# A change to a kernel

A Trainium2 kernel in Tile for eight cores. Each change is traced through the code before it is run; then its result is given, and at the end why.

## The inputs

From the reference program:

~~~python
kernel_name = 'mk_vit_tower_d1_tok_img1024_r4_007efb'
~~~

The reference program's inputs, by name, type and shape, before any split over the cores:

~~~text
x: bfloat16 [64, 3, 96, 96]
L0_tok_W: bfloat16 [256, 768]
L0_tok_b: bfloat16 [256]
L0_attn_g1: bfloat16 [256]
L0_attn_b1: bfloat16 [256]
L0_attn_Wa: bfloat16 [256, 256]
L0_attn_ba: bfloat16 [256]
L0_attn_Wb: bfloat16 [256, 256]
L0_attn_bb: bfloat16 [256]
L0_attn_Wc: bfloat16 [256, 256]
L0_attn_bc: bfloat16 [256]
L0_attn_g2: bfloat16 [256]
L0_attn_b2: bfloat16 [256]
L0_attn_W1: bfloat16 [256, 1024]
L0_attn_bm1: bfloat16 [1024]
L0_attn_W2: bfloat16 [1024, 256]
L0_attn_bm2: bfloat16 [256]
L0_ffn_w_q: bfloat16 [256, 2048]
L0_ffn_bn_gamma: bfloat16 [2048]
L0_ffn_bn_beta: bfloat16 [2048]
L0_ffn_keys: bfloat16 [8, 64, 2, 128]
L0_ffn_down_embed: bfloat16 [4096, 256]
L0_ffn_up_embed: bfloat16 [4096, 256]
~~~

## The kernel

This version passes the check below. Parts that the changes do not touch are left out, as marked.

~~~python
import numpy as np
import ml_dtypes
import concourse.bass as bass
from concourse import mybir
from concourse.masks import make_identity
F32 = mybir.dt.float32
BF16 = mybir.dt.bfloat16
I32 = mybir.dt.int32
I16 = mybir.dt.int16
F16 = mybir.dt.float16
ALU = mybir.AluOpType
ACT = mybir.ActivationFunctionType
AX = mybir.AxisListType
EPS = 1e-5
NHB = 8
PE, ACTE, DVE, POOL = (mybir.EngineType.PE, mybir.EngineType.Activation, mybir.EngineType.DVE, mybir.EngineType.Pool)
T = 288
TS = [128, 128, 32]
TO = [0, 128, 256]
NT = 3
HALF = [[0], [1, 2]]
HN = [128, 160]
HO = [0, 128]
D = 256
GROUPS = [list(range(8))]
def input_shard_spec():
    return {"x": (("core_a", "core_b", "hbm"), None, None, None)}
def _pos():
    d = D // 2
    w = np.power(np.float64(10000.0), 2.0 * np.arange(d) / d).astype(np.float32)
    w = w.astype(np.float64)
    return np.stack([np.sin(w), np.cos(w)], axis=1).reshape(-1).astype(np.float32)
def kernel(tc, ins, outs):
    nc = tc.nc
# ... lines 35 to 39 left out
    def nosync(later, earlier):
        tc.add_manual_dep(later.ins, earlier.ins.name,
                          mybir.DependencyInfo(mybir.DependencyClass.NoSync, mybir.DependencyReason.DATA), reason="order")
    with tc.sbuf_pool(name="cst", bufs=1) as cst, tc.sbuf_pool(name="wk", bufs=2) as wk, \
            tc.psum_pool(name="ps", bufs=4) as ps, tc.psum_pool(name="pacc", bufs=1) as pacc:
        marks = {}
        def bank(dtype=F32):
            return ps.tile([128, 512 if dtype == F32 else 1024], dtype, tag="b", name="b", bufs=5)
        ely = tc.sbuf_pool(name="ely", bufs=1)
        el = ely.__enter__()
        X = el.tile([48, 3, 16, 96], BF16, name="X")
        Wt = el.tile([128, 2, 768], BF16, name="Wt")
        rows3 = cst.tile([128, D], BF16, name="rows3")
        bm2r = cst.tile([128, D], BF16, name="bm2r")
        Vs = [cst.tile([128, 128], BF16, name="V%d" % i) for i in range(2)]
        Vs.append(cst.tile([32, 128], BF16, name="V2"))
        ident = cst.tile([128, 128], BF16, name="identt")
# ... lines 57 to 59 left out
        def ldx(c, eng):
            eng.dma_start(out=X[:, c].rearrange("k p w -> k (p w)"),
                          in_=x[:, c, :, :].rearrange("n (h p) w -> n h (p w)", p=16))
        wsrc = ins["L0_tok_W"][:, :].rearrange("(a e) k -> e a k", a=2)
        voff = {}
        rows = [0, 0, 0]
        def ldv(eng, nm, k, v):
            voff[nm] = (v, rows[v])
            eng.dma_start(out=Vs[v][rows[v]:rows[v] + k, :], in_=ins[nm][:].rearrange("(a b) -> a b", b=128))
            rows[v] += k
# ... lines 70 to 78 left out
        for nm in ("g1", "b1"):
            ldv(nc.scalar, "L0_attn_" + nm, 2, 0)
        nc.gpsimd.memset(Vs[1][:], 0.0)
        Wg = el.tile([128, 3, 2, D], BF16, name="Wg")
        for i, nm in enumerate(["a", "b", "c"]):
            nc.sync.dma_start(out=Wg[:, i], in_=ins["L0_attn_W" + nm][:, :].rearrange("(a p) e -> p a e", a=2))
        for nm in ("ba", "bb", "bc"):
# ... lines 86 to 89 left out
        W1 = el.tile([128, 2, 1024], BF16, name="W1")
        nc.sync.dma_start(out=W1[:], in_=ins["L0_attn_W1"][:, :].rearrange("(a p) e -> p a e", a=2))
        nc.gpsimd.dma_start(out=bm2r[0:1, :], in_=ins["L0_attn_bm2"][:].rearrange("(o d) -> o d", o=1))
        W2 = el.tile([128, 8, D], BF16, name="W2")
        nc.sync.dma_start(out=W2[:], in_=ins["L0_attn_W2"][:, :].rearrange("(a p) e -> p a e", a=8))
        Wq = el.tile([128, 2, 2048], BF16, name="Wq")
        nc.sync.dma_start(out=Wq[:], in_=ins["L0_ffn_w_q"][:, :].rearrange("(a p) e -> p a e", a=2))
        DT = cst.tile([128, 2, 4096], BF16, name="DT")
        for q in range(4):
            nc.sync.dma_start_transpose(out=DT[:, :, 1024 * q:1024 * q + 1024], in_=ins["L0_ffn_down_embed"][1024 * q:1024 * q + 1024, :])
        KT = cst.tile([128, 1024], BF16, name="KT")
# ... lines 101 to 103 left out
        UP = cst.tile([128, 32, D], BF16, name="UP")
        for q in range(2):
            nc.sync.dma_start(out=UP[:, 16 * q:16 * q + 16], in_=ins["L0_ffn_up_embed"][:, :].rearrange("(c p) d -> p c d", p=128)[:, 16 * q:16 * q + 16])
        zer = cst.tile([128, D], BF16, name="zer")
        nc.vector.memset(zer[:], 0.0)
        ones = cst.tile([128, 128], BF16, name="ones")
        nc.vector.memset(ones[:], 1.0)
        nhalf = cst.tile([128, 4], F32, name="nhalf")
        nc.vector.memset(nhalf[:], -0.5)
        accb = [pacc.tile([128, 512], F32, name="acc%d" % t, tag="acc%d" % t) for t in range(2)]
        acc = [accb[0][:, 0:D], accb[1][:, 0:D], accb[1][:, D:2 * D]]
        Xp = el.tile([48, 3, 6, 256], BF16, name="Xp")
        WtT = el.tile([128, 6, D], BF16, name="WtT")
        XT = el.tile([128, 6, 64, 6], BF16, name="XT")
        nc.vector.memset(XT[:, :, 48:64].rearrange("p k n w -> p k (n w)"), 0.0)
        def words(n, nm, step):
            w = cst.tile([128, n], F32, name=nm)
            nc.gpsimd.iota(w[:].bitcast(I32), pattern=[[0, n // 64], [step, 64]], base=0, channel_multiplier=0)
            return w
        KW = [[words(512, "kw%d%d" % (t, pp), 64 if pp == 0 else 1) for pp in range(2)] for t in range(2)]
        KW2 = [words(128, "kw2%d" % pp, 64 if pp == 0 else 1) for pp in range(2)]
        def hi(ap):
            return ap.bitcast(F16).rearrange("p (n two) -> p n two", two=2)[:, :, 1]
        def lo(ap):
            return ap.bitcast(I16).rearrange("p (n two) -> p n two", two=2)[:, :, 0]
        ident2 = cst.tile([128, 32], BF16, name="ident2")
# ... lines 130 to 133 left out
        mask4 = cst.tile([128, 4, 16], BF16, name="mask4")
# ... lines 135 to 137 left out
        iotaC = cst.tile([128, 32, 32], I16, name="iotaC")
        nc.gpsimd.iota(iotaC[:], pattern=[[1, 32], [0, 32]], base=0, channel_multiplier=0)
        iotaP = cst.tile([128, 128, 2], BF16, name="iotaP")
        nc.gpsimd.iota(iotaP[:], pattern=[[1, 128], [0, 2]], base=0, channel_multiplier=0, allow_small_or_imprecise_dtypes=True)
        hT = el.tile([128, 2, T], BF16, name="hT")
        yT = el.tile([128, 2, 384], BF16, name="yT")
        nc.gpsimd.memset(yT[:, :, T:384], 0.0)
        stt = [el.tile([128, 2, HN[hf]], BF16, name="stt%d" % hf) for hf in range(2)]
        h2T = el.tile([128, 2, T], BF16, name="h2T")
        gT = el.tile([128, 8, 384], BF16, name="gT")
        nc.gpsimd.memset(gT[:, :, T:384], 0.0)
        x4T = cst.tile([128, 2, T], BF16, name="x4T")
        hb = el.tile([128, NT, D], BF16, name="hb")
        VC = cst.tile([128, 3, 32], F32, name="VC")
        def col(nm, i):
            v, o = voff[nm]
            return VC[:, v, o + i:o + i + 1]
        def warm(cnt):
            for i in range(cnt):
                nc.tensor.matmul(wp[0][:, 0:D], lhsT=zer[:, 0:128], rhs=zer[:], start=True, stop=True, skip_group_check=True)
        def amm(t, o0, o1, lhsT, rhs, start=False, stop=False, m=128):
            return nc.tensor.matmul(acc[t][0:m, o0:o1], lhsT=lhsT, rhs=rhs, start=start, stop=stop, skip_group_check=True)
        class Norm:
            def __init__(self, name, hf, srcs):
                self.name, self.hf, self.srcs, self.ts = name, hf, srcs, HALF[hf]
                self.mv = cst.tile([128, len(self.ts), 2], F32, name="%smv%d" % (name, hf))
                self.xc = el.tile([128, len(self.ts), D], BF16, name="%sxc%d" % (name, hf))
            def bn(self, i):
                self.st = wk.tile([128, 6], F32, name="bnst", tag="bnst", bufs=3)
                nc.vector.bn_stats(self.st[:], self.srcs[self.ts[i]])
            def aggr(self, i):
                nc.vector.bn_aggr(self.mv[:, i, :], self.st[:])
            def stats(self):
                for i in range(len(self.ts)):
                    self.bn(i)
                    self.aggr(i)
            def rstd(self, eps, tag=""):
                k = len(self.ts)
                ve = cst.tile([128, k], F32, name="%sve%d%s" % (self.name, self.hf, tag))
                rs = cst.tile([128, k], F32, name="%srs%d%s" % (self.name, self.hf, tag))
                (nc.gpsimd if tag == "x" else nc.vector).tensor_scalar(ve[:], self.mv[:, :, 1], float(eps), None, ALU.add)
                marks[self.name + str(self.hf)] = nc.gpsimd.tensor_tensor(rs[:], ve[:], nhalf[:, 0:k], ALU.pow)
                return rs
            def center(self):
                for i, t in enumerate(self.ts):
                    nc.vector.tensor_scalar(self.xc[:, i], self.srcs[t], self.mv[:, i, 0:1], None, ALU.subtract)
            def diag(self, rs, tag=""):
                dg = el.tile([128, len(self.ts), 128], BF16, name="%sdg%d%s" % (self.name, self.hf, tag))
                for i in range(len(self.ts)):
                    nc.vector.tensor_scalar(dg[:, i], ident[:], rs[:, i:i + 1], None, ALU.mult)
                return dg
            def transp(self, dg, p=None):
                self.p = [bank() if p is None else p, bank()]
                for c in range(2):
                    for i, t in enumerate(self.ts):
                        o = TO[t] - HO[self.hf]
                        nc.tensor.matmul(self.p[c][:, o:o + TS[t]], lhsT=self.xc[:, i, c * 128:c * 128 + 128], rhs=dg[:, i, 0:TS[t]],
                                         start=True, stop=True, skip_group_check=True)
            def evac(self, dst, g=None, b=None):
                n = HN[self.hf]
                sl = slice(HO[self.hf], HO[self.hf] + n)
                if g is None:
                    nc.scalar.copy(dst[:, 0, sl], self.p[0][:, 0:n])
                    nc.vector.tensor_copy(dst[:, 1, sl], self.p[1][:, 0:n])
                else:
                    nc.scalar.activation(dst[:, 0, sl], self.p[0][:, 0:n], ACT.Identity, bias=col(b, 0), scale=col(g, 0))
                    nc.vector.tensor_scalar(dst[:, 1, sl], self.p[1][:, 0:n], col(g, 1), col(b, 1), ALU.mult, ALU.add)
        def biasmm(dst, nm, i, n):
            v, o = voff[nm]
            nc.tensor.matmul(dst, lhsT=Vs[v][:], rhs=ident[:, o + i:o + i + 1].broadcast_to((128, n)), start=True, stop=False, skip_group_check=True)
        GATES = [("a", ACT.Sigmoid, F32), ("b", ACT.Tanh, F32), ("c", ACT.Sigmoid, BF16)]
        gts = {}
        def gate(hf, gi):
            nm, fn, dt = GATES[gi]
            n = HN[hf]
            sl = slice(HO[hf], HO[hf] + n)
            p = bank()
            for ec in range(2):
                dst = p[:, ec * n:ec * n + n]
                biasmm(dst, "L0_attn_b" + nm, ec, n)
                for k in range(2):
                    nc.tensor.matmul(dst, lhsT=Wg[:, gi, k, ec * 128:ec * 128 + 128], rhs=hT[:, k, sl], start=False, stop=(k == 1), skip_group_check=True)
            g = gts[hf, gi] = el.tile([128, 2, n], dt, name="g%d%d" % (hf, gi))
            nc.scalar.activation(g[:].rearrange("p a b -> p (a b)"), p[:, 0:2 * n], fn)
        nus = {}
        def scan_in(hf):
            n = HN[hf]
            ga, gb = gts[hf, 0], gts[hf, 1]
            nu = nus[hf] = el.tile([128, 2, n], F32, name="nu%d" % hf)
            nc.vector.scalar_tensor_tensor(nu[:], ga[:], 1.0, gb[:], ALU.subtract, ALU.mult)
            for s0 in range(0, T, 36):
                if HO[hf] <= s0 < HO[hf] + n:
                    nc.vector.memset(ga[:, :, s0 - HO[hf]], 0.0)
        def scan(hf, ec):
            init = 0.0 if hf == 0 else stt[0][:, ec, HN[0] - 1:HN[0]]
            nc.vector.tensor_tensor_scan(stt[hf][:, ec], gts[hf, 0][:, ec], nus[hf][:, ec], init, ALU.mult, ALU.subtract)
        def scan_out(hf):
            nc.vector.tensor_tensor(yT[:, :, HO[hf]:HO[hf] + HN[hf]], gts[hf, 2][:], stt[hf][:], ALU.mult)
        def acc_x(hf, ln, dg):
            for i, t in enumerate(HALF[hf]):
                amm(t, 0, D, dg[:, i], ln.xc[:, i], start=(t < 2))
        def acc_y(hf):
            for t in HALF[hf]:
                for c in range(2):
                    amm(t, c * 128, c * 128 + 128, yT[:, c, TO[t]:TO[t] + 128], ident[:], stop=(c == 1))
        def acc_h(hf):
            for t in HALF[hf]:
                amm(t, 0, D, ident[:], hb[:, t])
                amm(t, 0, D, ones[:], bm2r[:])
        def mlp(hf, i):
            n = HN[hf]
            sl = slice(HO[hf], HO[hf] + n)
            per = 512 // n
            hs = range(i * per, min(8, i * per + per))
            p = bank()
            for hc in hs:
                dst = p[:, (hc - hs[0]) * n:(hc - hs[0]) * n + n]
                biasmm(dst, "L0_attn_bm1", hc, n)
                for k in range(2):
                    nc.tensor.matmul(dst, lhsT=W1[:, k, hc * 128:hc * 128 + 128], rhs=h2T[:, k, sl], start=False, stop=(k == 1), skip_group_check=True)
            nc.scalar.activation(gT[:, hs[0]:hs[-1] + 1, sl], p[:, 0:len(hs) * n].rearrange("p (h n) -> p h n", n=n), ACT.Gelu)
        def mlp2(hf, h0, h1):
            for hc in range(h0, h1):
                for t in HALF[hf]:
                    amm(t, 0, D, gT[:, hc, TO[t]:TO[t] + 128], W2[:, hc, :], stop=(hc == 7))
        qT = cst.tile([128, 16, T], BF16, name="qT")
        bst = cst.tile([128, 2, 16, 6], F32, name="bst")
        def q_mm(hf, i):
            n = HN[hf]
            sl = slice(HO[hf], HO[hf] + n)
            js = range(i * (512 // n), min(16, (i + 1) * (512 // n)))
            p = bank()
            for m, j in enumerate(js):
                for k in range(2):
                    nc.tensor.matmul(p[:, m * n:m * n + n], lhsT=Wq[:, k, j * 128:j * 128 + 128], rhs=x4T[:, k, sl],
                                     start=(k == 0), stop=(k == 1), skip_group_check=True)
            return hf, js, p
        def q_ev(q):
            hf, js, p = q
            n = HN[hf]
            sl = slice(HO[hf], HO[hf] + n)
            nc.scalar.copy(qT[:, js[0]:js[-1] + 1, sl], p[:, 0:len(js) * n].rearrange("p (h n) -> p h n", n=n))
        def q_bn(q, m0=0, m1=9):
            hf, js, p = q
            for j in js[m0:m1]:
                nc.vector.bn_stats(bst[:, hf, j, :], qT[:, j, HO[hf]:HO[hf] + HN[hf]])
        H = cst.tile([128, 32, T], BF16, name="H")
        DTv = DT[:].rearrange("d k (c p) -> d k c p", p=128)
        def h_mm(hf, i):
            n = HN[hf]
            sl = slice(HO[hf], HO[hf] + n)
            cs = range(i * (512 // n), min(32, (i + 1) * (512 // n)))
            p = bank()
            for m, c in enumerate(cs):
                for k in range(2):
                    nc.tensor.matmul(p[:, m * n:m * n + n], lhsT=DTv[:, k, c], rhs=x4T[:, k, sl],
                                     start=(k == 0), stop=(k == 1), skip_group_check=True)
            return hf, cs, p
        def h_ev(h):
            hf, cs, p = h
            n = HN[hf]
            sl = slice(HO[hf], HO[hf] + n)
            return nc.scalar.activation(H[:, cs[0]:cs[-1] + 1, sl], p[:, 0:len(cs) * n].rearrange("p (h n) -> p h n", n=n), ACT.Gelu_apprx_tanh)
        bv = bst[:].rearrange("p h j (two s) -> p h j two s", two=2)
        loc = cst.tile([128, 2, 16], F32, name="loc")
        Zs = cst.tile([128, 2, 16, 4], F32, name="Zs")
        def partial(hf):
            w = HN[hf] / 2.0
            me, m2 = bv[:, hf, :, :, 1], bv[:, hf, :, :, 2]
            z = Zs[:, :, :, 2 * hf:2 * hf + 2]
            tm = cst.tile([128, 16, 2], F32, name="tm%d" % hf)
            if hf == 0:
                nc.gpsimd.tensor_tensor(tm[:], me, me, ALU.mult)
                nc.gpsimd.tensor_scalar(z[:, 0], me, w, None, ALU.mult)
                nc.gpsimd.tensor_scalar(tm[:], tm[:], w, None, ALU.mult)
                nc.gpsimd.tensor_tensor(z[:, 1], tm[:], m2, ALU.add)
            else:
                nc.vector.tensor_tensor(tm[:], me, me, ALU.mult)
                nc.vector.tensor_scalar(z[:, 0], me, w, None, ALU.mult)
                nc.vector.scalar_tensor_tensor(z[:, 1], tm[:], w, m2, ALU.mult, ALU.add)
                nc.vector.tensor_reduce(loc[:], Zs[:], AX.X, ALU.add)
        hq = [(0, i) for i in range(8)] + [(1, i) for i in range(11)]
        hw = []
        def hmm(k=1):
            for _ in range(k):
                if hq:
                    hw.append(h_mm(*hq.pop(0)))
        def hev(k=1):
            for _ in range(k):
                if hw:
                    i = h_ev(hw.pop(0))
                    if "g11" in marks:
                        nosync(i, marks["g11"])
        fold = cst.tile([128, 192], BF16, name="fold")
        fold2 = cst.tile([128, 128], BF16, name="fold2")
        VC2 = VC[:, 2]
        with tc.manual_schedule(engines={PE, ACTE, DVE, POOL}):
# ... lines 335 to 360 left out
            hp0, hp1 = bank(), pacc.tile([128, 512], F32, name="warm", tag="warm")
            hsrc = [hp0[:, 0:D], hp1[:, 0:D], hp1[:, D:2 * D]]
            def tok(t):
                for kk in range(6):
                    nc.tensor.matmul(hsrc[t], lhsT=XTf[:, kk, TO[t]:TO[t] + 128], rhs=WtT[:, kk, :], start=(kk == 0 and t < 2), stop=False, skip_group_check=True)
                nc.tensor.matmul(hsrc[t], lhsT=ones[:], rhs=rows3[:], start=False, stop=True, skip_group_check=True)
            def vcols(v, k):
                p = bank(BF16)
                nc.tensor.transpose(p[:, 0:k], Vs[v][0:k], ident[0:k, 0:k])
                nc.scalar.copy(VC[:, v], p[:, 0:32])
            E2 = EPS * EPS / (1.0 + EPS)
            La, Lb = Norm("l1", 0, hsrc), Norm("l1", 1, hsrc)
            tok(0)
            La.stats()
            ra = La.rstd(E2, "e")
            nc.scalar.copy(hb[:, 0], hsrc[0])
            vcols(0, 128)
            La.center()
            o = voff["L0_attn_g1"][1]
            nc.vector.tensor_scalar(VC[:, 0, o:o + 2], VC[:, 0, o:o + 2], float((1.0 + EPS) ** -0.5), None, ALU.mult)
            tok(1)
            tok(2)
            da = La.diag(ra)
            La.transp(da)
            La.evac(hT, "L0_attn_g1", "L0_attn_b1")
            Lb.bn(0)
            Lb.aggr(0)
            Lb.bn(1)
            Lb.aggr(1)
            rb = Lb.rstd(E2, "e")
            ra2 = La.rstd(EPS, "x")
            rb2 = Lb.rstd(EPS, "x")
            warm(6)
            gate(0, 0)
            gate(0, 1)
            Lb.center()
            gate(0, 2)
            nc.scalar.copy(hb[:, 1], hsrc[1])
            nc.scalar.copy(hb[:, 2], hsrc[2])
            warm(8)
            db = Lb.diag(rb)
            Lb.transp(db)
            scan_in(0)
            warm(6)
            Lb.evac(hT, "L0_attn_g1", "L0_attn_b1")
            gate(1, 0)
            gate(1, 1)
            scan(0, 0)
            scan(0, 1)
            scan_out(0)
            da2 = La.diag(ra2, "x")
            db2 = Lb.diag(rb2, "x")
            warm(4)
            wp = [pacc.tile([128, 512], F32, name="warm", tag="warm")]
            acc_x(0, La, da2)
            acc_y(0)
            gate(1, 2)
            nc.scalar.preload_act_table(ACT.Gelu)
            Ma, Mb = Norm("l2", 0, acc), Norm("l2", 1, acc)
            scan_in(1)
            Ma.bn(0)
            scan(1, 0)
            Ma.aggr(0)
            ra = Ma.rstd(EPS)
            scan(1, 1)
            scan_out(1)
            warm(12)
            acc_x(1, Lb, db2)
            acc_y(1)
            vcols(1, 128)
            Ma.center()
            da = Ma.diag(ra)
            warm(4)
            Ma.transp(da)
            acc_h(0)
            Ma.evac(h2T, "L0_attn_g2", "L0_attn_b2")
            Mb.stats()
            rb = Mb.rstd(EPS)
            Mb.center()
            warm(4)
            mlp(0, 0)
            mlp(0, 1)
            mlp2(0, 0, 4)
            db = Mb.diag(rb)
            Mb.transp(db)
            Mb.evac(h2T, "L0_attn_g2", "L0_attn_b2")
            mlp2(0, 4, 8)
            mlp(1, 0)
            acc_h(1)
            Na, Nb = Norm("l3", 0, acc), Norm("l3", 1, acc)
            Na.stats()
            ra = Na.rstd(EPS)
            Na.center()
            da = Na.diag(ra)
            mlp(1, 1)
            Na.transp(da)
            Na.evac(x4T)
            mlp(1, 2)
            qa = []
            def qq(i):
                qa.append(q_mm(0, i))
                q_ev(qa[i])
            qq(0)
            mlp2(1, 0, 3)
            qq(1)
            nc.scalar.preload_act_table(ACT.Gelu_apprx_tanh)
            q_bn(qa[0])
            q_bn(qa[1])
            mlp2(1, 3, 6)
            for t in (1, 2):
                for hc in (6, 7):
                    amm(t, 0, D, gT[:, hc, TO[t]:TO[t] + 128], W2[:, hc, :], stop=(hc == 7))
            Nb.stats()
            rb = Nb.rstd(EPS)
            qq(2)
            qq(3)
            Nb.center()
            q_bn(qa[2], 0, 3)
            db = Nb.diag(rb)
            q_bn(qa[2], 3)
            q_bn(qa[3], 0, 3)
            hmm()
            hev()
            Nb.transp(db)
            Nb.evac(x4T)
            q_bn(qa[3], 3)
            qb = []
            for i in range(6):
                qb.append(q_mm(1, i))
                q_ev(qb[i])
                if i == 0:
                    partial(0)
                q_bn(qb[i])
                if i in (1, 3, 5):
                    hmm()
                    hev()
            partial(1)
            vcols(2, 32)
            nc.gpsimd.memset(fold[:], 0.0)
            nc.gpsimd.memset(fold2[:], 0.0)
            nc.gpsimd.tensor_tensor(fold[:, 64:128], ident[:, 0:64], ident[:, 64:128], ALU.add)
            nc.gpsimd.tensor_copy(fold2[:, 0:32], ident2[:])
            while 19 - len(hq) < NHB:
                hmm()
                hev()
            nc.scalar.preload_act_table(ACT.Sqrt)
            hmm(2)
            wp = [pacc.tile([128, 512], F32, name="warm", tag="warm")]
            warm(16)
        allst = cst.tile([128, 8, 32], F32, name="allst")
        tc.hold_ready_signals(GROUPS, marks["l31"].ins)
# ... lines 512 to 515 left out
        NTOT = 8.0 * T
        tot = cst.tile([128, 2, 16], F32, name="tot")
        nc.vector.tensor_reduce(tot[:].rearrange("p a b -> p (a b)"), allst[:].rearrange("p r f -> p f r"), AX.X, ALU.add)
        msq = cst.tile([128, 16], F32, name="msq")
        nc.vector.scalar_tensor_tensor(msq[:], tot[:, 0], -1.0 / (NTOT * NTOT), tot[:, 0], ALU.mult, ALU.mult)
        var = cst.tile([128, 16], F32, name="var")
        nc.vector.scalar_tensor_tensor(var[:], tot[:, 1], 1.0 / NTOT, msq[:], ALU.mult, ALU.add)
        nc.vector.tensor_scalar(var[:], var[:], 0.0, EPS, ALU.max, ALU.add)
        sd = cst.tile([128, 16], F32, name="sd")
        sq_i = nc.scalar.activation(sd[:], var[:], ACT.Sqrt)
        g11 = nc.scalar.preload_act_table(ACT.Gelu_apprx_tanh)
        nosync(g11, sq_i)
        marks["g11"] = g11
        rs = cst.tile([128, 16], F32, name="rsq")
        nc.vector.reciprocal(rs[:], sd[:])
        scl = cst.tile([128, 16], F32, name="scl")
        g0, b0 = voff["L0_ffn_bn_gamma"][1], voff["L0_ffn_bn_beta"][1]
        nc.vector.tensor_tensor(scl[:], rs[:], VC2[:, g0:g0 + 16], ALU.mult)
        KTs = cst.tile([128, 16, 64], BF16, name="KTs")
        KTv = KT[:].rearrange("d (h k p) -> d p h k", h=8, p=2)
        shf = cst.tile([128, 16], F32, name="shf")
        shb = cst.tile([128, 16], BF16, name="shb")
# ... lines 538 to 541 left out
        ely.__exit__(None, None, None)
        late = tc.sbuf_pool(name="late", bufs=1, reuse_waits="tile")
        lt = late.__enter__()
        def sim(dst, j, tsl, n):
            nc.tensor.matmul(dst, lhsT=qT[:, j, tsl], rhs=KTs[:, j, :], start=True, stop=False, skip_group_check=True)
            nc.tensor.matmul(dst, lhsT=shb[:, j:j + 1].broadcast_to((128, n)), rhs=KTv[:, j // 8, j % 8], start=False, stop=True, skip_group_check=True)
        def sims(t, fill=0):
            tsl = slice(TO[t], TO[t] + TS[t])
            kw = KW[t] if t < 2 else KW2
            if t < 2:
                for pp in range(2):
                    step = 4 if t == 0 else 8
                    for h0 in range(0, 8, step):
                        p = bank()
                        for h in range(h0, h0 + step):
                            sim(p[:, (h - h0) * 64:(h - h0) * 64 + 64], pp * 8 + h, tsl, 128)
                        nc.scalar.copy(hi(kw[pp][:, h0 * 64:(h0 + step) * 64]), p[:, 0:step * 64])
                    hmm(fill)
                    hev(fill)
            else:
                p = bank()
                for hg in range(4):
                    for pp in range(2):
                        for hh in range(2):
                            o = (pp * 2 + hh) * 64
                            sim(p[32 * hg:32 * hg + 32, o:o + 64], pp * 8 + hg * 2 + hh, tsl, 32)
                for pp in range(2):
                    nc.scalar.copy(hi(kw[pp][:]), p[:, pp * 128:pp * 128 + 128])
        def group(nh, name):
            g = dict(nh=nh)
            g["VV"] = wk.tile([128, 2, nh, 8], F32, name="VV" + name, bufs=1)
            g["S"] = wk.tile([128, nh * 28], F32, name="S" + name, bufs=1)
            g["R"] = wk.tile([128, nh * 8], F32, name="R" + name, bufs=1)
            g["P3"] = wk.tile([128, 3, nh * 8], BF16, name="P3" + name, bufs=1)
            g["PC"] = wk.tile([128, 2, nh * 8], I16, name="PC" + name, bufs=1)
            g["ex"] = wk.tile([128, nh, 8], F32, name="ex" + name, bufs=1)
            return g
        def best(t, g, o, pps=(0, 1)):
            kw = KW[t] if t < 2 else KW2
            for pp in pps:
                for h in range(8 if t < 2 else 2):
                    nc.vector.max(g["VV"][:, pp, o + h, :], kw[pp][:, h * 64:h * 64 + 64])
        def grid(g, eng, half):
            nh = g["nh"]
            dst = half(g["S"][:]).rearrange("p (h c) -> p h c", c=28)
            vx = half(g["VV"][:, 0].rearrange("p h k -> p (h k)")).rearrange("p (h k) -> p h k", k=8)
            vy = half(g["VV"][:, 1].rearrange("p h k -> p (h k)")).rearrange("p (h k) -> p h k", k=8)
            eng.tensor_tensor(dst[:, :, 0:16].rearrange("p h (a b) -> p h a b", a=2),
                              vx[:, :, 0:2].unsqueeze(3).broadcast_to((128, nh, 2, 8)),
                              vy[:, :, 0:8].unsqueeze(2).broadcast_to((128, nh, 2, 8)), ALU.add)
            eng.tensor_tensor(dst[:, :, 16:28].rearrange("p h (a b) -> p h a b", a=6),
                              vx[:, :, 2:8].unsqueeze(3).broadcast_to((128, nh, 6, 2)),
                              vy[:, :, 0:2].unsqueeze(2).broadcast_to((128, nh, 6, 2)), ALU.add)
        def pairs(g, eng):
            nh, R, PC, ex = g["nh"], g["R"], g["PC"], g["ex"]
            for h in range(nh):
                nc.vector.max(R[:, h * 8:h * 8 + 8], g["S"][:, h * 28:h * 28 + 28])
            Rh = hi(R[:]).rearrange("p (h k) -> p h k", k=8)
            nc.vector.tensor_scalar(PC[:, 0], lo(R[:]), 127, None, ALU.bitwise_and)
            nc.vector.tensor_scalar(PC[:, 1], lo(R[:]), 7, None, ALU.logical_shift_right)
            eng(g["P3"][:, 0:2], PC[:])
            nc.vector.tensor_tensor(ex[:], Rh, Rh[:, :, 0:1].broadcast_to((128, nh, 8)), ALU.subtract)
        def expo(g):
            nc.scalar.activation(g["ex"][:], g["ex"][:], ACT.Exp)
        def soft(g, name):
            nh, ex = g["nh"], g["ex"]
            sm = wk.tile([128, nh], F32, name="sm" + name, bufs=1)
            nc.vector.tensor_reduce(sm[:], ex[:], AX.X, ALU.add)
            nc.vector.reciprocal(sm[:], sm[:])
            nc.vector.tensor_tensor(g["P3"][:, 2].rearrange("p (h k) -> p h k", k=8), ex[:], sm[:].unsqueeze(2).broadcast_to((128, nh, 8)), ALU.mult)
        PTs = {}
        def transpose(t, P3, qs):
            npr = TS[t] // 2
            if t not in PTs:
                PTs[t] = (wk.tile([128, 3, npr], BF16, name="PT%d" % t, bufs=1), wk.tile([128, npr], I16, name="PI%d" % t, bufs=1))
            PT, PI = PTs[t]
            q0, k = qs[0], len(qs)
            if t == 2:
                Pz = wk.tile([128, k, 4, 16], BF16, name="Pz%d" % q0, bufs=1)
                nc.vector.tensor_tensor(Pz[:], (G1["PC"][:, :, 64:80] if q0 == 0 else P3[:, q0:q0 + k]).unsqueeze(2).broadcast_to((128, k, 4, 16)),
                                        mask4[:].unsqueeze(1).broadcast_to((128, k, 4, 16)), ALU.mult)
                P3 = Pz[:].rearrange("p a b c -> p a (b c)")
            else:
                P3 = P3[:, q0:q0 + k]
            p = bank()
            for g in range(2):
                for q in range(k):
                    dst = p[64 * g:64 * g + 64, q * npr:q * npr + npr]
                    if t < 2:
                        rhs = ident[:].rearrange("p (u g j) -> p g u j", g=2, j=32)[:, g]
                        dst = dst.rearrange("p (u j) -> p u j", j=32)
                    else:
                        rhs = ident2[:, 16 * g:16 * g + 16]
                    nc.tensor.matmul(dst, lhsT=P3[:, q, :], rhs=rhs, start=True, stop=True, skip_group_check=True)
            if 1 in qs:
                o = qs.index(1) * npr
                nc.scalar.copy(PI[:], p[:, o:o + npr])
            nc.scalar.copy(PT[:, q0:q0 + k].rearrange("p a b -> p (a b)"), p[:, 0:k * npr])
            return PT, PI
        GHs = [lt.tile([128, 32, TS[t]], BF16, name="GH%d" % t, tag="GH%d" % t) for t in range(NT)]
        def half_unit(t):
            return min(32, TS[t] // 2)
        B0s = {}
        later = []
        def onehotB0(t, u):
            PI = PTs[t][1]
            n = half_unit(t)
            usl = slice(u * n, u * n + n)
            B0 = B0s[t, u] = lt.tile([128, 32, 32], I16, name="B0", tag="B0", bufs=3)
            nc.gpsimd.tensor_tensor(B0[:, :, 0:n], PI[:, usl].unsqueeze(1).broadcast_to((128, 32, n)), iotaC[:, 0:32, 0:n], ALU.is_equal)
        def onehotB1(t, u):
            PT = PTs[t][0]
            n = half_unit(t)
            usl = slice(u * n, u * n + n)
            B0 = B0s.pop((t, u))
            B1 = lt.tile([128, 32, 32], BF16, name="B1", tag="B1", bufs=3)
            nc.gpsimd.tensor_tensor(B1[:, :, 0:n].bitcast(I16), B0[:, :, 0:n], PT[:, 2, usl].bitcast(I16).unsqueeze(1).broadcast_to((128, 32, n)), ALU.mult)
            return B1
        def onehotA(t, u, PP):
            PT, PI = PP
            n = half_unit(t)
            A = lt.tile([128, 16, 128, 2], BF16, name="A", tag="A", bufs=3)
            nc.vector.tensor_tensor(A[:, 0:n // 2], PT[:, 0, u * n:u * n + n].rearrange("p (a b) -> p a b", b=2).unsqueeze(2).broadcast_to((128, n // 2, 128, 2)),
                                    iotaP[:].unsqueeze(1).broadcast_to((128, n // 2, 128, 2)), ALU.is_equal)
            return A
        def build(t, u, A, B1, dve=(), late=()):
            n = half_unit(t)
            Gs = lt.tile([128, 32, 2, 32], BF16, name="Gs", tag="Gs", bufs=3)
            for v0 in range(0, n, 16):
                gps = [bank(), bank()]
                for v in range(v0, v0 + 16):
                    for g in range(2):
                        nc.tensor.matmul(gps[g][:, (v - v0) * 32:(v - v0) * 32 + 32], lhsT=A[64 * g:64 * g + 64, v // 2, :, v % 2],
                                         rhs=B1[64 * g:64 * g + 64, :, v], start=True, stop=True, skip_group_check=True)
                for g in range(2):
                    src = gps[g][:].rearrange("p (u c) -> p c u", c=32)
                    if (v0, g) in late:
                        later.append((Gs[:, :, g, v0:v0 + 16], src))
                    elif (v0, g) in dve:
                        nc.vector.tensor_copy(Gs[:, :, g, v0:v0 + 16], src)
                    else:
                        nc.scalar.copy(Gs[:, :, g, v0:v0 + 16], src)
            return Gs
        def weigh(t, u, Gs, parts=0):
            n = half_unit(t)
            def view(a):
                o = u * 64 + (TO[t] if a is H else 0)
                return a[:, :, o:o + 2 * n].rearrange("p c (g j) -> p c g j", g=2)
            for i in range(parts or n // 16):
                if parts:
                    cs, js = slice(i * 32 // parts, (i + 1) * 32 // parts), slice(0, n)
                else:
                    cs, js = slice(0, 32), slice(16 * i, 16 * i + 16)
                nc.vector.tensor_tensor(view(GHs[t])[:, cs, :, js], Gs[:, cs, :, js], view(H)[:, cs, :, js], ALU.mult)
        upb = {}
        def up(t, u, c0=0, c1=32):
            n = 2 * half_unit(t)
            k = 128 // n
            if c0 == 0:
                if (t, u) in ((1, 0), (2, 0)):
                    upb[t, u] = bank()[:, 0:D]
                else:
                    if t == 0 and u == 0:
                        upb["w"] = pacc.tile([128, 512], F32, name="warm", tag="warm")
                    upb[t, u] = upb["w"][:, 0:D] if (t, u) != (0, 1) else upb["w"][:, D:2 * D]
            ub = upb[t, u]
            for c in range(c0, c1):
                o = (c % k) * n
                nc.tensor.matmul(ub[o:o + n], lhsT=GHs[t][:, c, u * 64:u * 64 + n], rhs=UP[:, c, :],
                                 start=(c < k), stop=(c >= 32 - k), skip_group_check=True)
            if c1 == 32:
                upb[t, u] = wk.tile([128, D], BF16, name="ups", tag="ups", bufs=3)
                nc.scalar.copy(upb[t, u][:], ub)
        evs = [lt.tile([128, 8, D], BF16, name="every%d" % t, bufs=1) for t in range(NT)]
        def finish(t, u, r0, r1):
            amm(t, 0, D, fold2[:] if t == 2 else fold[:, 64 - 64 * u:192 - 64 * u], upb[t, u][:], stop=True)
            ob = wk.tile([128, D], BF16, name="ob", tag="ob", bufs=4)
            nc.scalar.copy(ob[r0:r1], acc[t][r0:r1])
            every = evs[t][r0:r1]
            recv = cc.sems[sent.pop(0)]
            cc.remote_dma_broadcast_einops(every, ob[r0:r1], remote_sem=recv, repeat="R p f -> S p R f")
            cc.wait_inc(recv, 16, acquire=[every])
            of = out[:, :, :].rearrange("n s d -> (n s) d").rearrange("(r k) d -> k r d", r=8)
            nc.sync.dma_start(out=of[TO[t] + r0:TO[t] + r1], in_=every)
        sent = [0, 1, 2, 3, 4]
        with tc.manual_schedule(engines={PE, ACTE, DVE, POOL}), \
                tc.collective(replica_groups=GROUPS, shared_outs=[e[:] for e in evs], sems=5) as cc:
            G0, G1 = group(8, "0"), group(10, "1")
            hev()
            sims(0)
            hmm()
            hev()
            sims(1)
            sims(2)
            warm(8)
            nc.scalar.preload_act_table(ACT.Exp)
            best(0, G0, 0)
            grid(G0, nc.vector, lo)
            grid(G0, nc.vector, hi)
            pairs(G0, nc.gpsimd.tensor_copy)
            expo(G0)
            transpose(0, G0["P3"][:], [0, 1])
            warm(5)
            best(1, G1, 0, [0])
            soft(G0, "0")
            PT0 = transpose(0, G0["P3"][:], [2])
            nc.scalar.preload_act_table(ACT.Gelu_apprx_tanh)
            while hq or hw:
                hmm()
                hev()
            nc.scalar.preload_act_table(ACT.Exp)
            best(1, G1, 0, [1])
            onehotB0(0, 0)
            B0a = onehotB1(0, 0)
            A0a = onehotA(0, 0, PT0)
            g0a = build(0, 0, A0a, B0a, late=[(16, 1)])
            warm(10)
            onehotB0(0, 1)
            B0b = onehotB1(0, 1)
            best(2, G1, 8)
            grid(G1, nc.vector, lo)
            grid(G1, nc.vector, hi)
            pairs(G1, nc.gpsimd.tensor_copy)
            PT2 = transpose(2, G1["P3"][:, :, 64:80], [0, 1])
            PT1 = transpose(1, G1["P3"][:, :, 0:64], [0, 1])
            warm(9)
            expo(G1)
            nc.scalar.copy(*later.pop(0))
            onehotB0(2, 0)
            onehotB0(1, 0)
            A0b = onehotA(0, 1, PT0)
            soft(G1, "1")
            g0b = build(0, 1, A0b, B0b, late=[(0, 1), (16, 0), (16, 1)])
            transpose(2, G1["P3"][:, :, 64:80], [2])
            transpose(1, G1["P3"][:, :, 0:64], [2])
            while later:
                nc.scalar.copy(*later.pop(0))
            B2 = onehotB1(2, 0)
            B1a = onehotB1(1, 0)
            weigh(0, 0, g0a)
            up(0, 0)
            A2 = onehotA(2, 0, PT2)
            weigh(0, 1, g0b)
            g2 = build(2, 0, A2, B2)
            A1a = onehotA(1, 0, PT1)
            onehotB0(1, 1)
            finish(0, 0, 0, 64)
            B1b = onehotB1(1, 1)
            up(0, 1)
            weigh(2, 0, g2)
            g1a = build(1, 0, A1a, B1a)
            A1b = onehotA(1, 1, PT1)
            up(2, 0)
            finish(0, 1, 64, 128)
            weigh(1, 0, g1a)
            g1b = build(1, 1, A1b, B1b, dve=[(16, 1)])
            finish(2, 0, 0, 32)
            up(1, 0)
            weigh(1, 1, g1b, parts=4)
            up(1, 1, 0, 16)
            finish(1, 0, 0, 64)
            up(1, 1, 16, 32)
            finish(1, 1, 64, 128)
        late.__exit__(None, None, None)
~~~

## The check

Each version is built for the chip and then run in the instruction-level simulator with its race detector on. The run must end, and the outputs must be finite and agree with the reference within bounds. A version can fail by a data race, a semaphore race, a deadlock, NaN or inf, wrong values, a read of memory that it has not written, or a refusal by the build. The simulator fills memory that was never written with NaN and refuses most reads of bytes that still belong to an earlier tile. Tile gives a tile its slot at its first write; tiles of one tag take their slots in the order in which the code first writes them, while other ready work may be reordered; a deadlock over slots is found when the kernel is built.

## Change 1, to the kernel above

~~~diff
--- before.py
+++ after.py
@@ -178,6 +178,13 @@
                 (nc.gpsimd if tag == "x" else nc.vector).tensor_scalar(ve[:], self.mv[:, :, 1], float(eps), None, ALU.add)
                 marks[self.name + str(self.hf)] = nc.gpsimd.tensor_tensor(rs[:], ve[:], nhalf[:, 0:k], ALU.pow)
                 return rs
+            def negmean(self):
+                self.nm = cst.tile([128, len(self.ts)], F32, name="%snm%d" % (self.name, self.hf))
+                nc.vector.tensor_scalar(self.nm[:], self.mv[:, :, 0], -1.0, None, ALU.mult)
+            def center_act(self):
+                nm = self.nm
+                for i, t in enumerate(self.ts):
+                    nc.scalar.activation(self.xc[:, i], self.srcs[t], ACT.Identity, bias=nm[:, i:i + 1], scale=1.0)
             def center(self):
                 for i, t in enumerate(self.ts):
                     nc.vector.tensor_scalar(self.xc[:, i], self.srcs[t], self.mv[:, i, 0:1], None, ALU.subtract)
@@ -395,6 +402,7 @@
             gate(0, 1)
             Lb.center()
             gate(0, 2)
+            vcols(1, 128)
             nc.scalar.copy(hb[:, 1], hsrc[1])
             nc.scalar.copy(hb[:, 2], hsrc[2])
             warm(8)
@@ -415,29 +423,28 @@
             acc_x(0, La, da2)
             acc_y(0)
             gate(1, 2)
-            nc.scalar.preload_act_table(ACT.Gelu)
             Ma, Mb = Norm("l2", 0, acc), Norm("l2", 1, acc)
             scan_in(1)
             Ma.bn(0)
-            scan(1, 0)
             Ma.aggr(0)
             ra = Ma.rstd(EPS)
+            Ma.negmean()
+            scan(1, 0)
+            Ma.center_act()
+            nc.scalar.preload_act_table(ACT.Gelu)
+            da = Ma.diag(ra)
+            warm(11)
+            Ma.transp(da)
             scan(1, 1)
             scan_out(1)
-            warm(12)
             acc_x(1, Lb, db2)
             acc_y(1)
-            vcols(1, 128)
-            Ma.center()
-            da = Ma.diag(ra)
-            warm(4)
-            Ma.transp(da)
             acc_h(0)
             Ma.evac(h2T, "L0_attn_g2", "L0_attn_b2")
+            warm(4)
             Mb.stats()
             rb = Mb.rstd(EPS)
             Mb.center()
-            warm(4)
             mlp(0, 0)
             mlp(0, 1)
             mlp2(0, 0, 4)
@@ -461,37 +468,36 @@
                 qa.append(q_mm(0, i))
                 q_ev(qa[i])
             qq(0)
-            mlp2(1, 0, 3)
-            qq(1)
             nc.scalar.preload_act_table(ACT.Gelu_apprx_tanh)
             q_bn(qa[0])
-            q_bn(qa[1])
-            mlp2(1, 3, 6)
+            mlp2(1, 0, 6)
             for t in (1, 2):
                 for hc in (6, 7):
                     amm(t, 0, D, gT[:, hc, TO[t]:TO[t] + 128], W2[:, hc, :], stop=(hc == 7))
             Nb.stats()
             rb = Nb.rstd(EPS)
+            Nb.negmean()
+            qq(1)
+            Nb.center_act()
             qq(2)
+            q_bn(qa[1])
+            db = Nb.diag(rb)
+            q_bn(qa[2], 0, 1)
+            Nb.transp(db)
+            Nb.evac(x4T)
             qq(3)
-            Nb.center()
-            q_bn(qa[2], 0, 3)
-            db = Nb.diag(rb)
-            q_bn(qa[2], 3)
-            q_bn(qa[3], 0, 3)
             hmm()
             hev()
-            Nb.transp(db)
-            Nb.evac(x4T)
-            q_bn(qa[3], 3)
+            q_bn(qa[2], 1)
             qb = []
             for i in range(6):
                 qb.append(q_mm(1, i))
                 q_ev(qb[i])
                 if i == 0:
+                    q_bn(qa[3])
                     partial(0)
                 q_bn(qb[i])
-                if i in (1, 3, 5):
+                if i in (2, 4):
                     hmm()
                     hev()
             partial(1)
@@ -727,7 +733,6 @@
         with tc.manual_schedule(engines={PE, ACTE, DVE, POOL}), \
                 tc.collective(replica_groups=GROUPS, shared_outs=[e[:] for e in evs], sems=5) as cc:
             G0, G1 = group(8, "0"), group(10, "1")
-            hev()
             sims(0)
             hmm()
             hev()
@@ -742,10 +747,11 @@
             expo(G0)
             transpose(0, G0["P3"][:], [0, 1])
             warm(5)
+            nc.scalar.preload_act_table(ACT.Gelu_apprx_tanh)
             best(1, G1, 0, [0])
             soft(G0, "0")
+            hmm(3)
             PT0 = transpose(0, G0["P3"][:], [2])
-            nc.scalar.preload_act_table(ACT.Gelu_apprx_tanh)
             while hq or hw:
                 hmm()
                 hev()
~~~

### Trace

1. The hunks, in order.
- `Norm` gains `negmean` (new `cst` tile `nm`, `[128, k]` F32) and `center_act` (ScalarE, PSUM source into `xc`).
- `vcols(1, 128)` moves up to just after `gate(0, 2)`; it uses one tag-`b` bank and writes `VC[:, 1]`.
- The `l2` block is reordered: `Ma.negmean`, `Ma.center_act`, `diag` and `transp` now precede `scan(1, 1)`, and warm counts and the Gelu preload move.
- The `l3` block moves `qq(1)`, `qq(3)`, `Nb.center_act`, `Nb.transp` and the `q_bn` pieces; `hmm`/`hev` pairs now run at i in (2, 4).
- In the last section the opening `hev()` is removed.
- A Gelu_apprx_tanh preload moves up, and `hmm(3)` is added before `PT0 = transpose(0, G0["P3"][:], [2])`.

2. `negmean` and `center_act`: is each operand legal and written first? `nm` is written on VectorE by `tensor_scalar(self.nm[:], self.mv[:, :, 0], -1.0, ...)`, after `aggr` has written `mv`. `center_act` reads `acc` in PSUM and takes `nm[:, i:i + 1]` as a per-partition bias. ScalarE may read PSUM, and its activation computes func(scale * in + bias), as the Trainium skill's ScalarE page states, so Identity gives x minus mean. The tile names are `l2nm0` and `l3nm1`, one of each. This closes with both producers written under those names.

3. `vcols(1, 128)` earlier: `Vs[1]` is filled by the memset and DMAs at the top, long before. Its bank is written by the transpose and read at once by `nc.scalar.copy(VC[:, v], ...)`. The first reader of column set 1 here is `Ma.evac`, still later. No hazard appears.

4. The `l2` block: could `acc[0]` be altered before `center_act` reads it? The order is `acc_x(0)`, `acc_y(0)`, `Ma.bn(0)`, `Ma.center_act()`, and only later `acc_h(0)`, which adds to `acc[0]`. Tile orders that write behind the read. `acc_x(1, ...)` starts a group for t=1 in `accb[1]`, another bank. `Ma.transp(da)` takes two tag-`b` banks, and `Ma.evac` frees them; `acc_x(1)`, `acc_y(1)` and `acc_h(0)` between them use no tag-`b` bank. On VectorE `scan(1, 1)` depends on the gates and on `scan(0, 1)`, and `scan_out(1)` on the gates, `scan(1, 0)` and `scan(1, 1)`, all earlier. Nothing circular arises.

5. The `l3` block. ACT order is `q_ev(qa[1])`, `center_act`, `q_ev(qa[2])`, `Nb.evac`, `q_ev(qa[3])`. DVE order is `Nb.stats`, the ve add, `negmean`, `q_bn(qa[1])`, `diag`, `q_bn(qa[2], 0, 1)`, evac, `q_bn(qa[2], 1)`. `center_act` needs `negmean`, which precedes any DVE wait on `qa[1]`. Does `partial(0)` see all sixteen entries? `qa[0]` and `qa[1]` are whole, `qa[2]` is split 0:1 and 1:9, and `q_bn(qa[3])` runs at i=0 just before `partial(0)`. 4 x 4 = 16 entries, complete. Each `q_mm` bank is evacuated by the `q_ev` straight after it, so banks do not pile up.

6. The `hmm` count. `hq` starts with 8 + 11 = 19. Pairs after `qq(3)`, at i=2 and at i=4 make 3 (formerly 4). `while 19 - len(hq) < NHB` runs pairs until 8 have been popped, with `hw` empty. Then `hmm(2)` gives 10 popped and `hw` = 2, so two tag-`b` banks stay held. The code between, lines 512 to 515 and 538 to 541, is left out; the printed lines hold no other `hev` there.

7. The final section, with the opening `hev()` gone. `hw` = 2 enters `sims(0)`, leaving 3 of 5 slots. Its `fill` is 0, so `hmm(0)` and `hev(0)` do nothing. Each `sims` bank is drained by its own `nc.scalar.copy`, so this runs. Then `hmm()` makes 3 and `hev()` makes 2. `sims(1)` and `sims(2)` run in the other three slots. `transpose(0, ..., [0, 1])` uses one bank and drains it by its copies to `PI` and `PT`. `warm` writes the separate `warm` bank.

8. Now `hmm(3)`. `len(hq)` is 19 - 11 = 8, so all three pops happen: `hw` = 2 + 3 = 5. Each entry holds a bank written by `h_mm` whose only reader is an `h_ev` not yet issued. Tag `b` has `bufs=5`, and acc0, acc1 and warm occupy the other three of the 8 PSUM banks, so all five slots are held.

9. Next line: `PT0 = transpose(0, G0["P3"][:], [2])` does `p = bank()` and writes it with `nc.tensor.matmul(dst, ...)`, a sixth tile. Is there a slot that some earlier instruction will free? The five holders are released only by `h_ev` activations, all issued from `while hq or hw:` below. On ACT the copy `nc.scalar.copy(PT[:, q0:q0 + k]..., p[:, 0:k * npr])` comes before those. The block is `tc.manual_schedule(engines={PE, ACTE, DVE, POOL})`, so ACT keeps written order. Hence the transpose matmul waits for an `h_ev`, that `h_ev` stands behind the `PT` copy, and the copy waits for the transpose matmul: a cycle.

10. Cross-check with the earlier count: formerly `hev()` took `hw` from 2 to 1, and the `hmm`/`hev` pair left 1, so the transpose had four slots. The cycle comes from two lines together: the removed `hev()` raises the held count by one and `hmm(3)` adds three. With the old `hev()`, held would be 4 and one slot would remain.

11. The preload moved before `soft(G0, "0")` follows `expo(G0)`, and the later Exp preload still precedes `expo(G1)`. The copies between need no special table, as the skill's ScalarE page lists copy in every set. This place closes.

12. Weighing: the data movements of steps 2 to 5 close on their producers. The slot cycle of step 9 does not depend on timing; it follows from five held slots and fixed ACT order, and the slot check of the build would meet it. The remaining doubt is an `hev` in the left-out lines. The forecast is a deadlock over tag `b`.

Verdict before the run: it deadlocks (chance of passing: 5 in 100).

### Result

The version deadlocked.

~~~text
concourse.bass_interp.DeadlockException: Deadlock detected!
Tile b_1209 (needed by I-1210, InstMatmult from kernel.py::641) is waiting for a slot of tag 'b' (without tag= or offset=, a tile's tag is its name) of pool 'ps' (bufs=5); all of that tag's slots are held by b_1040, b_1188, b_1195, b_1202, b_919.
If the tiles on a line above must be live at the same time, raise bufs= for their tag or give some of them another tag.
Core 0, ins I-1211, InstMatmult from kernel.py::641 deadlocked waiting for instruction I-1210, InstMatmult from kernel.py::641 to start in instruction I-1211
Core 0, ins I-1212, InstTensorCopy from kernel.py::645 deadlocked waiting for instruction I-1211, InstMatmult from kernel.py::641 to complete in instruction I-1212
Core 0, ins I-1212, InstTensorCopy from kernel.py::645 deadlocked waiting for instruction I-1210, InstMatmult from kernel.py::641 to complete in instruction I-1212
Core 0, ins I-1214, InstMatmult from kernel.py::300 deadlocked waiting for instruction I-1211, InstMatmult from kernel.py::641 to start in instruction I-1214
Core 0, ins I-1214, InstMatmult from kernel.py::300 deadlocked waiting for instruction I-1210, InstMatmult from kernel.py::641 to start in instruction I-1214
Core 0, ins I-1215, InstMatmult from kernel.py::300 deadlocked waiting for instruction I-1214, InstMatmult from kernel.py::300 to start in instruction I-1215
Core 0, ins I-1216, InstMatmult from kernel.py::300 deadlocked waiting for instruction I-1215, InstMatmult from kernel.py::300 to start in instruction I-1216
Core 0, ins I-1217, InstMatmult from kernel.py::300 deadlocked waiting for instruction I-1216, InstMatmult from /opt
~~~

## Trying a fix

Steps 8 and 9 found it. Holders b_919 and b_1040 are the two banks carried in `hw`; b_1188, b_1195 and b_1202 come from `hmm(3)`. Tile b_1209, written by I-1210 at line 641, is the transpose's; I-1212 is its `PT` copy at 645.

~~~diff
--- before.py
+++ after.py
@@ -751,5 +751,5 @@
             best(1, G1, 0, [0])
             soft(G0, "0")
-            hmm(3)
+            hmm(2)
             PT0 = transpose(0, G0["P3"][:], [2])
             while hq or hw:
~~~

With `hmm(2)`, four banks are held and the transpose takes the fifth, which its `PT` copy frees. The loop then takes that slot with one `hmm()` and drains the oldest entry, so the count never passes five, and it still empties the six items left in `hq`. The removed `hev()` and the early preload stay. Earlier transposes and `sims` have three slots. What remains is a second fault hidden behind the deadlock, perhaps in the reordered `l2` or `l3` blocks. Chance of passing: 90 in 100.

The patched version was refused by the build.

~~~text
(TensorTensor: I-1266)Source Kernel "test_kernel:timed_kernel"File "kernel.py",line 657 [ERROR] [NCC_EBIR039] Integer operation is_equal with dtype int16 not supported on Pool engine - This operation/dtype combination is not supported on Pool engine. Bitwise ops (and, or, xor, not) are only supported on DVE for 32-bit integers. abs_value_int is a unary op and not valid for TensorTensor.
~~~

### A second try, on top of the first

The slot deadlock is gone; a second fault it hid now shows: a refusal. Line 657, I-1266, is the Pool `tensor_tensor` in `onehotB0`. It compares `PI` and `iotaC`, both I16, by `ALU.is_equal`, and the build rejects that operation with int16 on Pool. Change 1 did not write the line, so no moved line brings it about. The comparison must keep its result in a form the build takes. `lo(R[:])` holds an index up to 4095, so its shift by 7 gives 0 to 31, exact in BF16, and `PT[:, 1]` already holds it. `onehotA` compares BF16 by `is_equal` on VectorE. The repair does the same, with `iotaC` and `B0` in BF16. The int16 product in `onehotB1` becomes a BF16 product on Pool, so that it does not lean on Pool int16 arithmetic either.

~~~diff
--- before.py
+++ after.py
@@ -136,6 +136,6 @@
         for hg in range(4):
             nc.gpsimd.memset(mask4[32 * hg:32 * hg + 32, hg, :], 1.0)
-        iotaC = cst.tile([128, 32, 32], I16, name="iotaC")
-        nc.gpsimd.iota(iotaC[:], pattern=[[1, 32], [0, 32]], base=0, channel_multiplier=0)
+        iotaC = cst.tile([128, 32, 32], BF16, name="iotaC")
+        nc.gpsimd.iota(iotaC[:], pattern=[[1, 32], [0, 32]], base=0, channel_multiplier=0, allow_small_or_imprecise_dtypes=True)
         iotaP = cst.tile([128, 128, 2], BF16, name="iotaP")
         nc.gpsimd.iota(iotaP[:], pattern=[[1, 128], [0, 2]], base=0, channel_multiplier=0, allow_small_or_imprecise_dtypes=True)
@@ -651,9 +651,9 @@
         later = []
         def onehotB0(t, u):
-            PI = PTs[t][1]
+            PT = PTs[t][0]
             n = half_unit(t)
             usl = slice(u * n, u * n + n)
-            B0 = B0s[t, u] = lt.tile([128, 32, 32], I16, name="B0", tag="B0", bufs=3)
-            nc.gpsimd.tensor_tensor(B0[:, :, 0:n], PI[:, usl].unsqueeze(1).broadcast_to((128, 32, n)), iotaC[:, 0:32, 0:n], ALU.is_equal)
+            B0 = B0s[t, u] = lt.tile([128, 32, 32], BF16, name="B0", tag="B0", bufs=3)
+            nc.vector.tensor_tensor(B0[:, :, 0:n], PT[:, 1, usl].unsqueeze(1).broadcast_to((128, 32, n)), iotaC[:, 0:32, 0:n], ALU.is_equal)
         def onehotB1(t, u):
             PT = PTs[t][0]
@@ -662,5 +662,5 @@
             B0 = B0s.pop((t, u))
             B1 = lt.tile([128, 32, 32], BF16, name="B1", tag="B1", bufs=3)
-            nc.gpsimd.tensor_tensor(B1[:, :, 0:n].bitcast(I16), B0[:, :, 0:n], PT[:, 2, usl].bitcast(I16).unsqueeze(1).broadcast_to((128, 32, n)), ALU.mult)
+            nc.gpsimd.tensor_tensor(B1[:, :, 0:n], B0[:, :, 0:n], PT[:, 2, usl].unsqueeze(1).broadcast_to((128, 32, n)), ALU.mult)
             return B1
         def onehotA(t, u, PP):
~~~

No Pool `is_equal` remains in the printed lines. Every replaced tile keeps its size, and multiplying by 0 or 1 is exact, so `B1` holds the same values. The comparison now takes a place in VectorE's fixed order. The fourth `B0` waits only for the Pool product of the first, issued long before, so no slot cycle is expected. Another refusal, in left-out lines or after this instruction, is the main risk. Chance of passing: 80 in 100.

The patched version passed the check.

With the two tries together neither the deadlock nor the refusal returned, in the build and in the simulator; no chip was used. It gives up one early `h_mm` and moves the `B0` comparison from Pool to VectorE. No run tested the BF16 product in `onehotB1` alone. "so no moved line brings it about" is not shown: the starting kernel passes with the same Pool `is_equal`, so why the build refused it only after the first try stays open.

## Why change 1 failed

A new tile of a full tag needs a slot that some instruction can free without waiting for that tile. Here the slots were filled by five banks under `bufs=5` in `bank()`, and the cycle was closed by the fixed ScalarE order of the manual schedule. Before the change, the opening `hev()` and the absence of `hmm(3)` left one bank held at `PT0`, and four slots free.

The refusal after the first try is a separate matter. Its message says that the build does not support `is_equal` with int16 on Pool. A comparison of small indices can be made on BF16 values, which hold 0 to 31 exactly, on VectorE. But the starting kernel passes with the int16 form on Pool, and no printed line shows why, so the runs do not show that change 1 made this fault.

On a chip. The build stops while the instructions are being ordered, so no program exists and nothing reaches a chip.

The trace in hindsight. Steps 6 to 9 decided the deadlock, and they hold. So does step 10's count of four held with the old `hev()`; the first try reached the same count by `hmm(2)`, and the deadlock did not return.

The trace did not foresee the refusal of the int16 comparison, whose line stands outside the hunks of change 1.

Step 3 rested partly on left-out lines, since the placing of the second norm's parameters in `Vs` is not fully printed. Step 6's doubt, an unseen `hev` in the left-out lines, is settled by the five holders. The patched version keeps the `l2` and `l3` reorderings of steps 4 and 5 as change 1 wrote them, and it passed.

To carry over. When a change issues producers earlier or drops a drain, count the banks of that tag held at each next `bank()`. Then check whether the instruction that frees one stands, on its in-order engine, behind the consumer of the new bank. A deadlock can hide a later refusal, so check each engine's operation and dtype as well.
